# A change to a kernel

A Trainium2 kernel in raw Bass. Each change is traced through the code before it is run; then its result is given, and at the end why.

## The inputs

From the reference program:

~~~python
kernel_name = 'mk_prb_d2_jaxref_r8_93bf14'
~~~

The reference program's inputs, by name, type and shape:

~~~text
L0_attn_x: float32 [8, 256, 128]
L0_attn_Wq: float32 [128, 128]
L0_attn_bq: float32 [128]
L0_attn_Wk: float32 [128, 32]
L0_attn_bk: float32 [32]
L0_attn_Wv: float32 [128, 32]
L0_attn_bv: float32 [32]
L0_attn_Wo: float32 [128, 128]
L0_attn_bo: float32 [128]
L0_ffn_Wg: float32 [128, 8]
L0_ffn_w1: float32 [128, 512]
L0_ffn_w2: float32 [512, 128]
L1_attn_W_in: float32 [128, 512]
L1_attn_conv_w: float32 [256, 1, 4]
L1_attn_conv_b: float32 [256]
L1_attn_A_log: float32 [256, 16]
L1_attn_D: float32 [256]
L1_attn_W_x: float32 [256, 16]
L1_attn_W_dt: float32 [256, 256]
L1_attn_b_dt: float32 [256]
L1_attn_W_out: float32 [256, 128]
L1_ffn_w1_w: float32 [512, 128]
L1_ffn_w1_s: float32 [512]
L1_ffn_w2_w: float32 [512, 128]
L1_ffn_w2_s: float32 [512]
L1_ffn_h1_w: float32 [512, 512]
L1_ffn_h1_s: float32 [512]
L1_ffn_h2_w: float32 [512, 512]
L1_ffn_h2_s: float32 [512]
L1_ffn_w3_w: float32 [128, 512]
L1_ffn_w3_s: float32 [128]
~~~

## The kernel

This version passes the check below. Parts that the changes do not touch are left out, as marked.

~~~python
import math
from contextlib import ExitStack
import numpy as np
import concourse.bass as bass
from concourse import mybir
F32, BF16 = mybir.dt.float32, mybir.dt.bfloat16
ALU, ACT, AX = mybir.AluOpType, mybir.ActivationFunctionType, mybir.AxisListType
P = 128
NB, T = 8, 256
NT = NB * T // P
TPB = T // P
NH, NKV, HD = 16, 4, 8
G = NH // NKV
NE = 8
DFF = 512
KC = DFF // P
DI = 256
CI = DI // P
NS = 16
TAPS = 4
GT = 512
NG = NB * T // GT
GB = GT // T
GTT = GT // P
LN_EPS = 1e-5
F32_EPS = float(np.finfo(np.float32).eps)
Q_PART = [0, 0, 0, 1, 1, 2]
K_PART = [0, 1, 2, 0, 1, 0]
Q_RUNS = ((0, 3, 0, 0), (3, 5, 1, 1), (5, 6, 2, 3))
K_RUNS = ((5, 6, 0), (3, 5, 0), (0, 3, 0))
NPART = 3
ROWS = HD * len(Q_PART)
MROWS = ROWS + NPART
HALF = 64
VW = 32
PACKS = (
# ... lines 37 to 41 left out
    (("fh2", (KC, DFF)),))
def reached(eng, sem, b, per, k):
    v = b * per + k
    if isinstance(v, int) and v <= 0:
        return
    eng.wait_ge(sem, v)
def settled(eng, sem, v):
    eng.wait_ge(sem, v)
ORDERS = dict(
    sync="""x_in head x_in constants0 ffn_weights x_in put 3*put_keys 2*put fetch put 3*put_keys 2*put fetch stack
# ... lines 52 to 102 left out
def run_order(order, pieces):
    count = {name: 0 for name in pieces}
    for token in order.split():
        times, _, name = token.rpartition("*")
        for _ in range(int(times or 1)):
            pieces[name](count[name])
            count[name] += 1
VG = NKV * HD + NE
VS = VW // 2
NWARM = 16
NV = 4
KEYS = ((0,), (1, 2, 3), (4, 5, 6, 7))
X_AFTER = "- v0 x1 x2 q1 q2 v1 x6"
Q_AFTER = "x0 x3 x4 k2 v2 q4 v4 m4"
KEYS_AFTER = "x7"
V_AFTER = "q0 m0 m1 m2 m3 q7 v5 p3"
M_AFTER = "x5 q3 q5 p1 p2 v6 p4 m6"
T_AFTER = "v3 p0 q6 m5 v7 m7 p5 p6"
P_AFTER = "t0 t1 t2 t3 t4 t5 t6 t7"
F_AFTER = "- f0 f1 h1 h2 f4 h3 h4"
O_AFTER = "f2 h0 f3 f5 f6 f7 h5 h6"
H_AFTER = "o0 o1 o2 o3 o4 o5 o6 o7"
CST = []
for _n in (P, P, NKV * HD, VG, 1, 1, 1, NH):
    CST.append((CST[-1][1] if CST else 0, (CST[-1][1] if CST else 0) + _n))
W_CST = CST[-1][1]
def layer0(nc, sb, sem, banks, a, w, t, done):
    x_sb = sb("x_sb", [P, NT, P])
# ... lines 131 to 138 left out
    w1, w2 = w12[:, 0:DFF], w12[:, DFF:].rearrange("p (k n) -> p k n", k=KC)
    xnT = [t["xnT1"][:, b * T:(b + 1) * T] for b in range(NB)]
    xn = [sb(f"xn_{p}", [P, TPB, P]) for p in range(2)]
    wq, wk4, wkx = (t["head"][:, k * P:(k + 1) * P] for k in (1, 2, 3))
    q_all, kx = t["dt"][:, 0, 0, 0:T], t["dt"][:, 0, 0, T:2 * T]
    pt_more = t["hb"].rearrange("p s c n -> p (s c) n")
    k_own = t["hb"].rearrange("p s c (e n) -> p (s c) e n", e=2)
    bst, mv = sb("bst", [P, NT, 6]), sb("mv", [P, NT, 2])
    std, rstd, nmr = sb("std", [P, NT]), sb("rstd", [P, NT]), sb("nmr", [P, NT])
    srt, gex = sb("srt", [P, TPB, NE]), sb("gex", [P, TPB, NE])
    gd, g4, g2 = sb("gd", [P, TPB, NE]), sb("g4", [P, TPB, 4]), sb("g2", [P, TPB, 2])
    gz, gp2, gs = sb("gz", [P, TPB, 1]), sb("gp2", [P, TPB, 2]), sb("gs", [P, TPB, 1])
    grz, grm = sb("grz", [P, TPB, 1]), sb("grm", [P, TPB, 1])
    gm, gq, gate = sb("gm", [P, TPB, 1]), sb("gq", [P, TPB, 2]), sb("gate", [P, TPB, 1])
    warm_in = sb("warm_in", [P, 384], BF16)
    sb("spare", [P, 1442 - NT - P])
    pt = sb("pt", [P, 8, 512])
    k_st[1] = sb("k_st1", [HALF + MROWS, NKV, T], BF16)
    v_sb = [sb(f"v_sb{p}", [P, TPB, NKV, VS + VW]) for p in range(NV)]
    mx = sb("mx", [P, NH, TPB])
    negm, negm_rest = sb("negm", [TPB * NH, P]), sb("negm_rest", [TPB * NH, P])
    m_parts = sb("m_parts", [TPB * NH, NPART, P], BF16)
    o_sb = sb("o_sb", [P, 2, 512])
    on = sb("on", [P, TPB, P])
    oT = sb("oT", [P, T])
    rden = sb("rden", [P, 32])
    cst = sb("cst", [P, W_CST])
    wo, bo_bc, bv_bc, wvg, bq_c, bk_c, bkx_c, own = (cst[:, lo:hi] for lo, hi in CST)
    spark = sb("spark", [P, 1])
    ident, x1 = t["ident"], t["x1"]
    xb_sb = x1
    s_bank, st_bank = (banks[0], banks[1], banks[5]), (banks[2], banks[3], banks[6])
    bP, bX = banks[4], banks[7]
    half0, half1 = bX[:, 0:T], bX[:, T:2 * T]
    X_PARTS = ((0, TPB), (TPB, 4 * TPB), (4 * TPB, NT))
    ld_x = [sem(f"ld_x{k}") for k in range(len(X_PARTS))]
    ld_head, ld_cst, ld_ffn = (sem(n) for n in ("ld_head", "ld_cst", "ld_ffn"))
    warm_end = sem("warm_end")
    spark_ok, warm_ok, kx_ok, own_ok, sc0_ok = (
        sem(n) for n in ("spark_ok", "warm_ok", "kx_ok", "own_ok", "sc0_ok"))
    sc_ok, sc2_ok, stk_ok, mrow_ok = ([sem(f"{n}{p}") for p in range(2)]
                                      for n in ("sc_ok", "sc2_ok", "stk_ok", "mrow_ok"))
    kz_ok, fill_ok = sem("kz_ok"), sem("fill_ok")
    qa_ok = sem("qa_ok")
    init_p, xb_ok, nm0_ok = sem("init_p"), sem("xb_ok"), sem("nm0_ok")
    st_bn, st_mv, st_sd, st_rs = sem("st_bn"), sem("st_mv"), sem("st_sd"), sem("st_rs")
    k_ps, k_ok, k_split, kscr_ok, kx_ps = (sem(n) for n in ("k_ps", "k_ok", "k_split", "kscr_ok", "kx_ps"))
    (xn_ok, xnT_ps, xnT_ok, q_ps, q_ok, q_split, scr_ok, mT_ps, negm_ok, msplit,
     h_ps, h_ok, v_ps, v_ok, srt_ok, gex_ok, gch, f_ps, y_ok, s_ps, mx_ok, st_ps, p_ok, pv_ok,
     o_ok, ot_ps, rd_ok, on_ok, oT_ps, oT_ok, w_ps, x1_ok, gr_ok) = [
        sem(n) for n in (
            "xn_ok", "xnT_ps", "xnT_ok", "q_ps", "q_ok", "q_split", "scr_ok", "mT_ps",
            "negm_ok", "msplit", "h_ps", "h_ok", "v_ps", "v_ok", "srt_ok", "gex_ok", "gch",
            "f_ps", "y_ok", "s_ps", "mx_ok", "st_ps", "p_ok", "pv_ok", "o_ok", "ot_ps", "rd_ok",
            "on_ok", "oT_ps", "oT_ok", "w_ps", "x1_ok", "gr_ok")]
    done.update(xn_ok=xn_ok, xb_ok=xb_ok, v_ok=v_ok, srt_ok=srt_ok, stk_ok=stk_ok, p_ok=p_ok, on_ok=on_ok, o_ok=o_ok, x1_ok=x1_ok, ot_ps=ot_ps, st_ps=st_ps, pv_ok=pv_ok, mx_ok=mx_ok, y_ok=y_ok)
    NRUN = len(Q_RUNS)
    NMR = NPART
    NGC = 8
    LAST = NB - 1
    NS3 = LAST * NH
    def st(b, n):
        return st_bank[(b * NH + n) % 3 if b < LAST else 0]
    def prob(b, n):
        return pt[:, n % 8, :] if n < 8 or b == LAST else pt_more[:, n - 8, :]
    def score_bank(b, n):
        return s_bank[(b * NH + n) % 3 if b < LAST else (n + 1) % 2]
    def score_free(eng, b, n):
        if b < LAST:
            reached(eng, mx_ok, b, NH, n - 2)
        else:
            reached(eng, mx_ok, b, NH, n - 1 if n > 1 else (-2, 0)[n])
    def group_of(b):
        return next(j for j, batches in enumerate(KEYS) if b in batches)
    def key_bank(j):
        return half0 if j == 2 else st_bank[1][:, 0:T]
    EMPTIED = dict(x=((xnT_ok, 1),), q=((q_ok, 1),), k=((k_ok, 1),), v=((v_ok, 1), (srt_ok, TPB)), m=((negm_ok, 1),),
                   t=((oT_ok, 1),), p=((x1_ok, 1),), h=((on_ok, 1),), f=((y_ok, 1),), o=((o_ok, 1),))
    def emptied(eng, before, n):
        name = before.split()[n]
        if name == "-":
            return
        for signal, per in EMPTIED[name[0]]:
            eng.wait_ge(signal, per * (int(name[1:]) + 1))
        if name == "q0":
            eng.wait_ge(q_split, 1)
            eng.wait_ge(qa_ok, 1)
    def x_part(b):
        return next(k for k, (lo, hi) in enumerate(X_PARTS) if TPB * b < hi)
    def sync_pieces(eng):
        def scratch(b):
            return (a["q_scr"][b:b + 1].rearrange("o p c n -> (o p) c n"),
                    a["k_scr"][b:b + 1].rearrange("o p c n -> (o p) c n"))
        def put(n):
            b, k = n // NRUN, n % NRUN
            q_out, _ = scratch(b)
            c0, c1, pq, when = Q_RUNS[k]
            if b == 0 and when == 1:
                when = 2
            reached(eng, *((q_ok, b, 1, 1) if when == 0 else (q_split, b, 3, when)))
            eng.dma_start(q_out[:, c0:c1, :],
                          qk_parts[:, pq:pq + 1, 0:T].broadcast_to([P, c1 - c0, T])).then_inc(scr_ok, 16)
        def put_keys(n):
            j, k = n // NRUN, n % NRUN
            first, last = KEYS[j][0], KEYS[j][-1]
            k_out = a["k_scr"][first:last + 1].rearrange("o p c n -> (o p) c n")
            c0, c1, p0 = K_RUNS[k]
            when = (0, 2 if j == 0 else 1, 3)[k]
            reached(eng, *((k_ok, j, 1, 1) if when == 0 else (k_split, j, 3, when)))
            eng.dma_start(k_out[:, c0:c1, :], qk_parts[0:NKV * HD * len(KEYS[j]), p0:p0 + c1 - c0,
                                                       T:2 * T]).then_inc(kscr_ok, 16)
# ... lines 250 to 255 left out
            def k_rows(lo, hi):
                return eng.dma_start(k_st[b % 2][0:ROWS, lo:hi, :],
                                     k_out[lo * HD:hi * HD].rearrange("(h d) c n -> (d c) h n", d=HD))
            def q_rows(lo, hi):
                return eng.dma_start(q_st[b % 2][0:ROWS, lo:hi, :],
                                     q_out[lo * HD:hi * HD].rearrange("(h d) c n -> (d c) h n", d=HD))
# ... lines 262 to 274 left out
        def rows(n):
            b, p = n // NPART, n % NPART
            reached(eng, *((negm_ok, b, 1, 1) if p == 0 else (msplit, b, 3, (1, 3)[p - 1])))
            reached(eng, st_ps, b - 2, NH, NH)
            eng.dma_start(q_st[b % 2][HALF + ROWS + p:HALF + ROWS + p + 1, :, :].rearrange("o h n -> o (h n)"),
                          m_parts[:, p, :]).then_inc(mrow_ok[b % 2], 16)
        def stack(b):
            q_out, k_out = scratch(b)
            reached(eng, kscr_ok, group_of(b), 16 * NRUN, 16 * NRUN)
            reached(eng, scr_ok, b, 16 * NRUN, 16 * NRUN)
            reached(eng, st_ps, b - 2, NH, NH)
            if b < 2:
                eng.wait_ge(init_p, 2 + b)
            for dst, src in ((q_st, q_out), (k_st, k_out)):
                eng.dma_start(dst[b % 2][HALF:HALF + ROWS, :, :],
                              src.rearrange("(h d) c n -> (d c) h n", d=HD)).then_inc(stk_ok[b % 2], 16)
        def loads(n):
            b = 1 + n
            reached(eng, sc2_ok[b % 2], b // 2, 16, 16)
            dst, src = t["loads"][n]
            eng.dma_start(dst, src).then_inc(done["ld"][n], 16)
        def x_in(k):
            lo, hi = X_PARTS[k]
            eng.dma_start(x_sb[:, lo:hi, :], a["x"][:, lo:hi, :]).then_inc(ld_x[k], 16)
        def head(n):
            eng.dma_start(t["head"][:, :], a["head"]).then_inc(ld_head, 16)
        def constants0(n):
            eng.dma_start(cst[:, :], a["cst"]).then_inc(ld_cst, 16)
        def ffn_weights(n):
            eng.dma_start(w12[:, :], a["w12"]).then_inc(ld_ffn, 16)
        return dict(x_in=x_in, head=head, constants0=constants0, ffn_weights=ffn_weights, put=put, put_keys=put_keys, fetch=fetch, rows=rows,
                    stack=stack, loads=loads)
    def tensor_pieces(eng):
# ... lines 308 to 352 left out
        def pv(n):
            b, grp = n // 4, n % 4
            gp, kt = grp // 2, grp % 2
            reached(eng, p_ok, b, NH, 4 * grp + 4)
            if grp == 0:
                emptied(eng, O_AFTER, b)
                reached(eng, v_ok, b, 1, 1)
            at = VS * (1 - gp)
            for kv in range(NKV):
                last = mm(bP[kv * VW:(kv + 1) * VW, :], v_sb[b % NV][:, kt, kv, at:at + VW],
                          prob(b, 4 * grp + kv), start=(grp == 0), stop=(grp == 3))
            last.then_inc(pv_ok, 1)
        def heads(b):
            emptied(eng, H_AFTER, b)
            reached(eng, o_ok, b, 1, 1)
            for q in range(TPB):
                for g in range(2):
                    c = q * 2 + g
                    last = eng.transpose(bP[:, c * P:(c + 1) * P],
                                         o_sb[:, b % 2, g * T + q * P:g * T + (q + 1) * P], ident[:, :])
            last.then_inc(ot_ps, 1)
        def ffn_in(n):
            b, half = n // 2, n % 2
            if half == 0:
                eng.wait_ge(ld_ffn, 16)
                reached(eng, xnT_ok, b, 1, 1)
                emptied(eng, F_AFTER, b)
            else:
                reached(eng, h_ok, b, 2, 1)
            for j in range(2):
                c = 2 * half + j
                last = mm(bP[:, j * T:(j + 1) * T], w1[:, c * P:(c + 1) * P], xnT[b],
                          start=True, stop=True)
            last.then_inc(h_ps, 1)
        def ffn_out(b):
            reached(eng, h_ok, b, 2, 2)
            for q in range(TPB):
                for c in range(KC):
                    last = mm(bP[:, q * P:(q + 1) * P], hT[:, c, q * P:(q + 1) * P], w2[:, c, :],
                              start=(c == 0), stop=(c == KC - 1))
            last.then_inc(f_ps, 1)
        def back(b):
            reached(eng, on_ok, b, 1, 1)
            emptied(eng, T_AFTER, b)
            for q in range(TPB):
                last = eng.transpose(half1[:, q * P:(q + 1) * P], on[:, q, :], ident[:, :])
            last.then_inc(oT_ps, 1)
        def proj_out(b):
            reached(eng, oT_ok, b, 1, 1)
            emptied(eng, P_AFTER, b)
            for q in range(TPB):
                last = mm(half1[:, q * P:(q + 1) * P], oT[:, q * P:(q + 1) * P], wo[:, :],
                          start=True, stop=True)
            last.then_inc(w_ps, 1)
        def max_rows(b):
            reached(eng, mx_ok, b, NH, NH)
            emptied(eng, M_AFTER, b)
            eng.transpose(half1[0:TPB * NH, 0:P], mx[:, :, :].rearrange("p h q -> p (h q)"),
                          ident[:, :]).then_inc(mT_ps, 1)
        def v_gate(b):
            eng.wait_ge(ld_cst, 16)
            reached(eng, xnT_ok, b, 1, 1)
            emptied(eng, V_AFTER, b)
            for q in range(TPB):
                last = mm(half1[:, q * VG:(q + 1) * VG], xnT[b][:, q * P:(q + 1) * P], wvg[:, :],
                          start=True, stop=True)
            last.then_inc(v_ps, 1)
        def xn_transposes(b):
            eng.wait_ge(ld_head, 16)
            reached(eng, xn_ok, b, 1, 1)
            emptied(eng, X_AFTER, b)
            for q in range(TPB):
                last = eng.transpose(half0[:, q * P:(q + 1) * P], xn[b % 2][:, q, :], ident[:, :])
            last.then_inc(xnT_ps, 1)
        def warm(n):
            if n == 0:
                eng.wait_ge(warm_ok, 1)
            for _ in range(2):
                last = mm(st_bank[2][:, 0:256], warm_in[:, 0:P], warm_in[:, P:3 * P], start=True, stop=True)
            if n == NWARM - 1:
                last.then_inc(warm_end, 1)
        def project(b):
            reached(eng, xnT_ok, b, 1, 1)
            emptied(eng, Q_AFTER, b)
            mm(half0, wq[:, :], xnT[b], start=True, stop=True).then_inc(q_ps, 1)
            if b == 0:
                mm(st_bank[0][:, 0:T], wkx[:, :], xnT[b], start=True, stop=True).then_inc(kx_ps, 1)
        def project_keys(j):
            reached(eng, xnT_ok, KEYS[j][-1], 1, 1)
            if j == 1:
                eng.wait_ge(k_ok, 1)
                eng.wait_ge(k_split, 1)
            if j == 2:
                emptied(eng, KEYS_AFTER, 0)
            for i, b in enumerate(KEYS[j]):
                last = mm(key_bank(j)[32 * i:32 * i + 32, :], wk4[:, 0:NKV * HD], xnT[b], start=True, stop=True)
            last.then_inc(k_ps, 1)
        return dict(S=scores, A=attend_scores, pv=pv, heads=heads, ffn_in=ffn_in, ffn_out=ffn_out, back=back,
                    proj_out=proj_out, max_rows=max_rows, v_gate=v_gate, xn_transposes=xn_transposes,
                    project=project, project_keys=project_keys, warm=warm)
    def scalar_pieces(eng):
        act = eng.activation
        def roots(n):
            eng.wait_ge(spark_ok, 2)
            act(spark[:, :], spark[:, :], ACT.Sqrt)
        def deviation0(k):
            lo, hi = X_PARTS[k]
            eng.wait_ge(st_mv, k + 1)
            act(std[:, lo:hi], mv[:, lo:hi, 1], ACT.Sqrt, bias=t["eps"][:, 0:1]).then_inc(st_sd, 1)
        def normalised(b):
            eng.wait_ge(st_rs, 2 * x_part(b) + 2)
            if b == 1:
                eng.wait_ge(xn_ok, 1)
            reached(eng, xnT_ps, b - 2, 1, 1)
            for q in range(TPB):
                c = b * TPB + q
                last = act(xn[b % 2][:, q, :], x_sb[:, c, :], ACT.Identity, bias=nmr[:, c:c + 1], scale=rstd[:, c:c + 1])
            last.then_inc(xn_ok, 1)
        def o_out(b):
            reached(eng, pv_ok, b, 4, 4)
            reached(eng, ot_ps, b - 2, 1, 1)
            act(o_sb[:, b % 2, :], bP[:, :], ACT.Copy).then_inc(o_ok, 1)
        def xn_out(b):
            reached(eng, xnT_ps, b, 1, 1)
            act(xnT[b], half0, ACT.Copy).then_inc(xnT_ok, 1)
        def negated_maxima(b):
            reached(eng, mT_ps, b, 1, 1)
            reached(eng, msplit, b - 1, 3, 3)
            reached(eng, mrow_ok[(b - 1) % 2], (b - 1) // 2, 16 * NMR, 16 * NMR)
            act(m_parts[:, 0, :], half1[0:TPB * NH, 0:P], ACT.Copy, scale=-1.0)
            act(negm[:, :], half1[0:TPB * NH, 0:P], ACT.Copy, scale=-1.0).then_inc(negm_ok, 1)
        def relu(n):
            b, half = n // 2, n % 2
            reached(eng, h_ps, b, 2, half + 1)
            reached(eng, f_ps, b - 1, 1, 1)
            act(hT[:, 2 * half:2 * half + 2, :],
                bP[:, :].rearrange("p (c n) -> p c n", c=2), ACT.Relu).then_inc(h_ok, 1)
        def q_out(b):
            eng.wait_ge(ld_cst, 16)
            reached(eng, q_split, b - 1, 3, 3)
            reached(eng, scr_ok, b - 1, 16 * NRUN, 16 * NRUN)
            reached(eng, q_ps, b, 1, 1)
            if b == 0:
                eng.wait_ge(qa_ok, 1)
            if b > 0:
                act(qk[:, 0:T], half0, ACT.Identity, bias=bq_c[:, 0:1])
            act(qk_parts[:, 0, 0:T], half0, ACT.Identity, bias=bq_c[:, 0:1]).then_inc(q_ok, 1)
        def k_out(j):
            r = slice(0, NKV * HD * len(KEYS[j]))
            eng.wait_ge(ld_cst, 16)
            reached(eng, k_split, j - 1, 3, 3)
            reached(eng, kscr_ok, j - 1, 16 * NRUN, 16 * NRUN)
            reached(eng, k_ps, j, 1, 1)
            if j > 0:
                act(qk[r, T:2 * T], key_bank(j)[r, :], ACT.Identity, bias=bk_c[r, 0:1])
            act(qk_parts[r, 0, T:2 * T], key_bank(j)[r, :], ACT.Identity, bias=bk_c[r, 0:1]).then_inc(k_ok, 1)
        def wide_out(n):
            eng.wait_ge(ld_cst, 16)
            eng.wait_ge(kx_ps, 1)
            act(kx, st_bank[0][:, 0:T], ACT.Identity, bias=bkx_c[:, 0:1]).then_inc(kx_ok, 1)
        def own_keys(pair):
            if pair == 0:
                eng.wait_ge(kx_ok, 1)
            for e in range(2):
                last = act(k_own[:, pair, e, :], kx, ACT.Copy, scale=own[:, 2 * pair + e:2 * pair + e + 1])
            last.then_inc(own_ok, 1)
        def gate_exp(b):
            reached(eng, gch, b, NGC, 1)
            reached(eng, gch, b - 1, NGC, NGC)
            act(gex[:, :, :], gd[:, :, :], ACT.Exp).then_inc(gex_ok, 1)
        def probabilities(n):
            b, n = n // NH, n % NH
            reached(eng, st_ps, b, NH, n + 1)
            if n % 4 == 0:
                reached(eng, pv_ok, b - 1, 4, n // 4 + 1)
                if b == LAST and n >= 8:
                    reached(eng, pv_ok, b, 4, n // 4 - 1)
            act(prob(b, n), st(b, n)[:, :], ACT.Exp, scale=HD ** -0.5).then_inc(p_ok, 1)
        return dict(roots=roots, deviation0=deviation0, normalised=lambda n: normalised(n + 1), o_out=o_out, xn_out=xn_out, negated_maxima=negated_maxima,
                    relu=relu, q_out=q_out, k_out=k_out, gate_exp=gate_exp, wide_out=wide_out, own_keys=own_keys, E=probabilities)
    def vector_pieces(eng):
        def ones(n):
            eng.memset(spark[:, :], 1.0).then_inc(spark_ok, 1)
            eng.memset(t["eps"][:, :], LN_EPS).then_inc(spark_ok, 1)
            eng.memset(warm_in[:, :], 1.0).then_inc(warm_ok, 1)
        def clear_values(p):
            eng.memset(v_sb[p][:, :, :, :], 0.0).then_inc(done["dv"], 1)
            eng.wait_ge(done["dv"], 2 * p + 1)
            eng.memset(v_sb[p][:, :, :, VS + HD:VS + HD + 1], 1.0).then_inc(done["dv"], 1)
        def moments(k):
            lo, hi = X_PARTS[k]
            eng.wait_ge(ld_x[k], 16)
            for c in range(lo, hi):
                eng.bn_stats(bst[:, c, :], x_sb[:, c, :]).then_inc(st_bn, 1)
            eng.wait_ge(st_bn, hi)
            for c in range(lo, hi):
                last = eng.bn_aggr(mv[:, c, :], bst[:, c, :])
            last.then_inc(st_mv, 1)
        def inverse(k):
            lo, hi = X_PARTS[k]
            eng.wait_ge(st_sd, k + 1)
            eng.reciprocal(rstd[:, lo:hi], std[:, lo:hi]).then_inc(st_rs, 1 if k > 0 else 2)
            if k == len(X_PARTS) - 1:
                return
            if k == 0:
                eng.wait_ge(st_rs, 1)
                for c in range(lo, hi):
                    last = eng.tensor_scalar(xn[0][:, c, :], x_sb[:, c, :], mv[:, c, 0:1], rstd[:, c:c + 1],
                                             ALU.subtract, ALU.mult)
                last.then_inc(xn_ok, 1)
                return
            eng.wait_ge(st_rs, 2 * k + 1)
            eng.scalar_tensor_tensor(nmr[:, lo:hi], mv[:, lo:hi, 0], -1.0, rstd[:, lo:hi],
                                     ALU.mult, ALU.mult).then_inc(st_rs, 1)
        def maxima(n):
            b, n = n // NH, n % NH
            pair, q = n // TPB, n % TPB
            reached(eng, s_ps, b, NH, n + 1)
            if n == 0:
                reached(eng, mT_ps, b - 1, 1, 1)
            eng.tensor_reduce(mx[:, 2 * pair:2 * pair + 2, q], score_bank(b, n)[:, :].rearrange("p (h k) -> p h k", h=2),
                              AX.X, ALU.max).then_inc(mx_ok, 1)
        def heads(b):
            reached(eng, ot_ps, b, 1, 1)
            eng.reciprocal(rden[:, :].rearrange("p (s o) -> p s o", o=1),
                           bP[:, :].rearrange("p (s w) -> p s w", w=VS)[:, :, HD:HD + 1]).then_inc(rd_ok, 1)
            reached(eng, rd_ok, b, 1, 1)
            reached(eng, oT_ps, b - 1, 1, 1)
            v = bP[:, :].rearrange("p (q c e w) -> p q c e w", q=TPB, e=2, w=VS)
            r = rden[:, :].rearrange("p (q c e) -> p q c e", q=TPB, e=2)
            for e in range(2):
                last = eng.tensor_tensor(on[:, :, e * P // 2:(e + 1) * P // 2].rearrange("p q (c d) -> p q c d", d=HD),
                                         v[:, :, :, e, 0:HD],
                                         r[:, :, :, e:e + 1].broadcast_to([P, TPB, NH // 2, HD]), ALU.mult)
            last.then_inc(on_ok, 1)
        def v_out(b):
            if b < NV:
                eng.wait_ge(done["dv"], 2 * b + 2)
            if b == 0:
                eng.wait_ge(ld_cst, 16)
# ... lines 593 to 602 left out
        def back_out(b):
            reached(eng, oT_ps, b, 1, 1)
            reached(eng, w_ps, b - 1, 1, 1)
            eng.tensor_copy(oT[:, :], half1).then_inc(oT_ok, 1)
        def residual(b):
            reached(eng, w_ps, b, 1, 1)
            reached(eng, y_ok, b, 1, 1)
            c = b * TPB
            eng.tensor_tensor(x1[:, c:c + TPB, :], xb_sb[:, c:c + TPB, :],
                              half1.rearrange("p (q n) -> p q n", q=TPB), ALU.add).then_inc(x1_ok, 1)
            reached(eng, x1_ok, b, 1, 1)
            for q in range(TPB):
                eng.bn_stats(t["bst1"][:, c + q, :], x1[:, c + q, :]).then_inc(done["bn1"], 1)
        def gate_sum(b):
            reached(eng, gch, b, NGC, 4)
            eng.reciprocal(grz[:, :, :], gz[:, :, :]).then_inc(gr_ok, 1)
        def gate_norm(b):
            reached(eng, gch, b, NGC, 6)
            eng.tensor_scalar(gm[:, :, :], gs[:, :, :], F32_EPS, None, ALU.max).then_inc(gr_ok, 1)
            reached(eng, gr_ok, b, 3, 2)
            eng.reciprocal(grm[:, :, :], gm[:, :, :]).then_inc(gr_ok, 1)
        def gated(b):
            reached(eng, f_ps, b, 1, 1)
            reached(eng, gch, b, NGC, NGC)
            settled(eng, xb_ok, x_part(b) + 1)
            for q in range(TPB):
                row = xb_sb[:, b * TPB + q, :]
                last = eng.scalar_tensor_tensor(row, bP[:, q * P:(q + 1) * P], gate[:, q, 0:1], row,
                                                ALU.mult, ALU.add)
            last.then_inc(y_ok, 1)
        def clear_keys(n):
            reached(eng, st_ps, LAST - 2, NH, NH)
            eng.memset(k_st[1][HALF:HALF + ROWS, :, :], 0.0).then_inc(kz_ok, 1)
        def wide_q(n):
            eng.wait_ge(ld_cst, 16)
            eng.wait_ge(q_ps, 1)
            eng.tensor_scalar(q_all, half0, bq_c[:, 0:1], None, ALU.add).then_inc(qa_ok, 1)
        def first_split(n):
            r, c, src, bias, ready, parted = ((slice(0, P), slice(0, T), half0, bq_c, q_ok, q_split),
                                              (slice(0, NKV * HD), slice(T, 2 * T), key_bank(0), bk_c, k_ok, k_split))[n]
            eng.wait_ge(ready, 1)
            eng.scalar_tensor_tensor(qk_rest[r, c], src[r, :], bias[r, 0:1], qk_parts[r, 0, c],
                                     ALU.add, ALU.subtract).then_inc(parted, 1)
            eng.wait_ge(parted, 1)
            eng.tensor_copy(qk_parts[r, 1, c], qk_rest[r, c]).then_inc(parted, 1)
            eng.wait_ge(parted, 2)
            eng.tensor_tensor(qk_parts[r, 2, c], qk_rest[r, c], qk_parts[r, 1, c], ALU.subtract).then_inc(parted, 1)
        return dict(ones=ones, clear_values=clear_values, clear_keys=clear_keys, wide_q=wide_q, first_split=first_split, moments=moments, inverse=inverse, M=maxima, heads=heads, v_out=v_out,
                    back_out=back_out, residual=residual, gate_sum=gate_sum, gate_norm=gate_norm, gated=gated)
    def gpsimd_pieces(eng):
        TT = eng.tensor_tensor
        def ones(n):
            for p in range(2):
                eng.memset(k_st[p][:, :, :], 1.0).then_inc(init_p, 1)
            eng.wait_ge(init_p, 2)
            eng.memset(k_st[1][HALF // 2:HALF, :, :], 0.0).then_inc(init_p, 1)
            eng.wait_ge(init_p, 3)
        def shifted0(n):
            k = len(X_PARTS) - 1
            lo, hi = X_PARTS[k]
            eng.wait_ge(st_rs, 2 * k + 1)
            TT(nmr[:, lo:hi], mv[:, lo:hi, 0], rstd[:, lo:hi], ALU.mult).then_inc(nm0_ok, 1)
            eng.wait_ge(nm0_ok, 1)
            eng.tensor_scalar(nmr[:, lo:hi], nmr[:, lo:hi], -1.0, None, ALU.mult).then_inc(st_rs, 1)
        def biased(k):
            lo, hi = X_PARTS[k]
            eng.wait_ge(k_split, 3)
            eng.wait_ge(ld_x[k], 16)
            eng.wait_ge(ld_cst, 16)
            for c in range(lo, hi, TPB):
                last = TT(xb_sb[:, c:c + TPB, :], x_sb[:, c:c + TPB, :],
                          bo_bc[:, :].rearrange("p (o n) -> p o n", o=1).broadcast_to([P, TPB, P]), ALU.add)
            last.then_inc(xb_ok, 1)
        def split_q(b):
            c = slice(0, T)
            reached(eng, q_ok, b, 1, 1)
            TT(qk_parts[:, 1, c], qk[:, c], qk_parts[:, 0, c], ALU.subtract).then_inc(q_split, 1)
            TT(qk_rest[:, c], qk[:, c], qk_parts[:, 0, c], ALU.subtract).then_inc(q_split, 1)
            reached(eng, q_split, b, 3, 2)
            TT(qk_parts[:, 2, c], qk_rest[:, c], qk_parts[:, 1, c], ALU.subtract).then_inc(q_split, 1)
        def split_k(j):
            r, c = slice(0, NKV * HD * len(KEYS[j])), slice(T, 2 * T)
            reached(eng, k_ok, j, 1, 1)
            TT(qk_parts[r, 1, c], qk[r, c], qk_parts[r, 0, c], ALU.subtract).then_inc(k_split, 1)
            TT(qk_rest[r, c], qk[r, c], qk_parts[r, 0, c], ALU.subtract).then_inc(k_split, 1)
            reached(eng, k_split, j, 3, 2)
            TT(qk_parts[r, 2, c], qk_rest[r, c], qk_parts[r, 1, c], ALU.subtract).then_inc(k_split, 1)
        def gate_step(n):
            b, k = n // NGC, n % NGC
            reached(eng, gch, b, NGC, k)
            if k == 0:
                reached(eng, srt_ok, b, 2, 2)
                reached(eng, gex_ok, b - 1, 1, 1)
                TT(gd[:, :, :], srt[:, :, :], srt[:, :, 0:1].broadcast_to([P, TPB, NE]),
                   ALU.subtract).then_inc(gch, 1)
            if k == 1:
                reached(eng, gex_ok, b, 1, 1)
# ... lines 700 to 704 left out
            if k == 4:
                reached(eng, gr_ok, b, 3, 1)
                TT(gp2[:, :, :], gex[:, :, 0:2], grz[:, :, :].broadcast_to([P, TPB, 2]), ALU.mult).then_inc(gch, 1)
            if k == 5:
                TT(gs[:, :, :], gp2[:, :, 0:1], gp2[:, :, 1:2], ALU.add).then_inc(gch, 1)
            if k == 6:
                reached(eng, gr_ok, b, 3, 3)
                TT(gq[:, :, :], gp2[:, :, :], grm[:, :, :].broadcast_to([P, TPB, 2]), ALU.mult).then_inc(gch, 1)
            if k == 7:
                reached(eng, y_ok, b - 1, 1, 1)
                TT(gate[:, :, :], gq[:, :, 0:1], gq[:, :, 1:2], ALU.add).then_inc(gch, 1)
        def maxima_split(b):
            reached(eng, negm_ok, b, 1, 1)
            TT(m_parts[:, 1, :], negm[:, :], m_parts[:, 0, :], ALU.subtract).then_inc(msplit, 1)
            TT(negm_rest[:, :], negm[:, :], m_parts[:, 0, :], ALU.subtract).then_inc(msplit, 1)
            reached(eng, msplit, b, 3, 2)
            TT(m_parts[:, 2, :], negm_rest[:, :], m_parts[:, 1, :], ALU.subtract).then_inc(msplit, 1)
        return dict(ones=ones, biased=biased, shifted0=shifted0, split_q=lambda n: split_q(n + 1), split_k=lambda n: split_k(n + 1), G=gate_step, maxima_split=maxima_split)
    return dict(sync=sync_pieces, tensor=tensor_pieces, scalar=scalar_pieces, vector=vector_pieces,
                gpsimd=gpsimd_pieces)
NPAIR = 4
ND0, ND1, ND2 = 6, 17, 8
NRD = ND0 + ND1 + ND2
TANH_Z, TANH_X, TANH_FFN = (0, 1, 2, 3), (0, 1), (0,)
# ... lines 729 to 744 left out
def layer1(nc, sb, sem, banks, w, t, early, done, out):
    x1, ident, bst1 = t["x1"], t["ident"], t["bst1"]
    (win, wdt, wx, wout, w1, w2, h1, h2, w3) = (t[n] for n in
        ("win", "wdt", "wx", "wout", "f1", "f2", "fh1", "fh2", "f3"))
    mv, std, rstd, nega, wx_p, sel, xn, xnT, xc, xs, zs, acc, b_full, b_parts, dt, b_rest, b_cut = (
        early[n] for n in ("mv1", "std1", "rstd1", "nega", "wx_p", "sel", "xn1", "xnT1", "xc", "xs",
                           "zs", "acc", "b_full", "b_parts", "dt", "b_rest", "b_cut"))
# ... lines 752 to 759 left out
    def da(n):
        k = n % NRD
        if k < ND0:
            return early["da_0"][:, k, :, :]
        return da_1[:, k - ND0, :, :] if k < ND0 + ND1 else da_2[:, k - ND0 - ND1, :, :]
    pA, pB = banks[5], banks[6]
    NB1 = 8
    def f_bank(g, c):
        return banks[(0, 1)[c % 2] if g == 0 else (0, 1, 4, 7)[c]]
    def b_bank(g, s):
        return banks[3 if g == 0 and s < NB1 else 2 + s % 2]
# ... lines 771 to 777 left out
    NXB = 3
    NIA = 6
    NBS = 3
    NPI = 4
    PARTS = ((0, 2 * GTT), (2 * GTT, NT))
    EARLY_G = 2
    def z_done(eng, g, k):
        reached(eng, zm_ok if g in TANH_Z else z_ok, g, 2, k)
    def x_done(eng, g):
        reached(eng, xm_ok if g in TANH_X else xs_ok, g, 2, 2)
    def out_bank(g, q):
        return pA if g == NG - 1 and q >= GTT // 2 else pB
    def out_first(g, q):
        return GTT // 2 if out_bank(g, q) is pA else 0
    def out_last(g, q):
        return GTT // 2 - 1 if g == NG - 1 and q < GTT // 2 else GTT - 1
    def cols(g):
        return slice(g * GT, (g + 1) * GT)
    def sync_pieces(eng):
        def b_rows(g):
            b_mem = w["b_scr"][g:g + 1].rearrange("o r c -> (o r) c")
            reached(eng, bsp, g, NBS, NBS)
            eng.dma_start(b_mem, b_cut[:, :, :].rearrange("r p n -> r (p n)")).then_inc(b_put, 16)
            reached(eng, b_put, g, 16, 16)
            reached(eng, b_ps, g - 2, NS, NS)
            eng.dma_start(b_parts[:, g % 2, :].rearrange("r (j n) -> r j n", j=GTT),
                          b_mem.rearrange("(j s) (p n) -> (s p) j n", j=GTT, p=NPART)).then_inc(b_got, 16)
        def out_dma(g, h):
            reached(eng, o_ok, g, 2, h + 1)
            at = g * GTT + h * GTT // 2
            eng.dma_start(out[:, at:at + GTT // 2, :], x1[:, at:at + GTT // 2, :]).then_inc(out_ok, 16)
        def landed(n):
            eng.wait_ge(out_ok, 16 * 2 * NG)
        return dict(b_rows=b_rows, out=lambda n: out_dma(n // 2, n % 2), landed=landed)
    def tensor_pieces(eng):
        mm = eng.matmul
        def b_row(g, s):
            if s == 0:
                reached(eng, b_got, g, 16, 16)
                if g == 0:
                    settled(eng, done["p_ok"], (NB - 1) * NH)
            if g == 0 and s == NB1:
                settled(eng, done["p_ok"], NB * NH)
            reached(eng, scan, g, 2 * NS, 2 * s if g == 0 and s < NB1 else 2 * (s - 1))
            mm(b_bank(g, s)[:, :], sel[:, s, :], b_parts[:, g % 2, :], start=True, stop=True).then_inc(b_ps, 1)
        def ffn_first(g, c):
# ... lines 824 to 836 left out
            mm(fa[:, :], w1[:, c * P:(c + 1) * P], xnT[:, cols(g)], start=True, stop=True)
            mm(fb[:, :], w2[:, c * P:(c + 1) * P], xnT[:, cols(g)], start=True, stop=True).then_inc(l1_ps, 1)
        def second(g, n):
            c, half = n // 2, n % 2
            if half == 0:
                reached(eng, h0_ok, g, KC, KC)
                if g == 0:
                    eng.wait_ge(done["ld"][2], 16)
                    reached(eng, g2_ok, g, KC, c - 1)
            for k in range(2 * half, 2 * half + 2):
                last = mm(f_bank(g, c)[:, :], h1[:, k, c * P:(c + 1) * P], sil[:, k, :],
                          start=(k == 0), stop=(k == KC - 1))
            last.then_inc(l2_ps, 1)
        def third(g, n):
            c, half = n // 2, n % 2
            if half == 0:
                reached(eng, g2_ok, g, KC, KC)
                if g == 0:
                    eng.wait_ge(done["ld"][3], 16)
                    reached(eng, g3_ok, g, KC, c - 1)
            for k in range(2 * half, 2 * half + 2):
                last = mm(f_bank(g, c)[:, :], h2[:, k, c * P:(c + 1) * P], g2[:, k, :],
                          start=(k == 0), stop=(k == KC - 1))
            last.then_inc(l3_ps, 1)
        def x_transposes(g):
            reached(eng, xn_ok, g, 1, 1)
            if g > 0:
                reached(eng, dt_ok, g - 1, CI, 1)
            else:
                settled(eng, done["mx_ok"], (NB - 1) * NH)
            for q in range(GTT):
                last = eng.transpose(pA[:, q * P:(q + 1) * P], xn[:, g % 2, q, :], ident[:, :])
            last.then_inc(xT_ps, 1)
        def x_in(g, c):
            if c == 0:
                eng.wait_ge(done["ld"][0], 16)
                reached(eng, xT_ok, g, 1, 1)
            if c == 1:
                if g == 0:
                    settled(eng, done["p_ok"], (NB - 1) * NH)
                reached(eng, dt_ok, g - 1, CI, CI)
            if c >= 2:
                reached(eng, conv, g, 6, 3 * (c - 1))
            mm((pA, pB)[c % 2][:, :], win[:, c * P:(c + 1) * P], xnT[:, cols(g)], start=True,
               stop=True).then_inc(win_ps, 1)
        def b_in(g):
            x_done(eng, g)
            z_done(eng, g, 1)
            settled(eng, i_pool, NPI)
            for c in range(CI):
                for j in range(GTT):
                    last = mm(pA[32 * j:32 * j + 32, 0:P], wx_p[:, c, :], xs[:, g % 2, c, j * P:(j + 1) * P],
                              start=(c == 0), stop=(c == CI - 1))
            last.then_inc(bx_ps, 1)
        def step_in(g, c):
            if c == 0:
                reached(eng, bx_ok, g, 1, 1)
            else:
                z_done(eng, g, 2)
                reached(eng, o_ok, g - 2, 2, 2)
            for k in range(CI):
                last = mm((pA, pB)[c][:, :], wdt[:, k, c * P:(c + 1) * P], xs[:, g % 2, k, :],
                          start=(k == 0), stop=(k == CI - 1))
            last.then_inc(dt_ps, 1)
# ... lines 901 to 933 left out
    def scalar_pieces(eng):
        act = eng.activation
        def deviation(part):
            lo, hi = PARTS[part]
            eng.wait_ge(st_ok, part + 1)
            act(std[:, lo:hi], mv[:, lo:hi, 1], ACT.Sqrt, bias=t["eps"][:, 0:1]).then_inc(sd_ok, 1)
        def ffn_silu(g, c):
            reached(eng, l1_ps, g, KC, c + 1)
            reached(eng, l2_ps, g - 1, 2 * KC, 2 * KC)
            if g == 0:
                settled(eng, done["xn_ok"], NB)
                settled(eng, done["xb_ok"], NXB)
                settled(eng, i_act, NIA)
            func, scale = (ACT.Tanh, f1_half) if g in TANH_FFN else (ACT.Silu, t["f1s"])
            act(sil[:, c, :], f_bank(g, 2 * (c % 2))[:, :], func, scale=scale[:, c:c + 1]).then_inc(sil_ok, 1)
        def taps(g, c):
            reached(eng, win_ps, g, 4, c + 1)
            if g > 0:
                x_done(eng, g - 1)
            act(xc[:, c, :], (pA, pB)[c][:, :], ACT.Identity, bias=t["cb"][:, c:c + 1],
                scale=t["cw"][:, c, TAPS - 1:TAPS]).then_inc(cv_ok, 1)
        def gate_z(g, c):
            reached(eng, win_ps, g, 4, c + 3)
            reached(eng, y_ok, g - 2, CI, CI)
            if g in TANH_Z:
                last = act(zs[:, g % 2, c, :], (pA, pB)[c][:, :], ACT.Tanh, scale=0.5)
            else:
                last = act(zs[:, g % 2, c, :], (pA, pB)[c][:, :], ACT.Silu)
            last.then_inc(z_ok, 1)
        def gate_x(g, c):
            reached(eng, conv, g, 6, 3 * c + 3)
            reached(eng, dt_ps, g - 2, 2, 2)
            if g in TANH_X:
                last = act(xs[:, g % 2, c, :], xc[:, c, :], ACT.Tanh, scale=0.5)
            else:
                last = act(xs[:, g % 2, c, :], xc[:, c, :], ACT.Silu)
            last.then_inc(xs_ok, 1)
        def normalise(g):
            reached(eng, xT_ps, g - 2, 1, 1)
            eng.wait_ge(xn_ok, EARLY_G)
            eng.wait_ge(nm_ok, 2)
            for q in range(GTT):
                c = g * GTT + q
                last = act(xn[:, g % 2, q, :], x1[:, c, :], ACT.Identity, bias=nmean[:, c:c + 1], scale=rstd[:, c:c + 1])
            last.then_inc(xn_ok, 1)
        def x_out(g):
            reached(eng, xT_ps, g, 1, 1)
            act(xnT[:, cols(g)], pA[:, :], ACT.Copy).then_inc(xT_ok, 1)
        def b_in(g):
            reached(eng, bx_ps, g, 1, 1)
            reached(eng, bsp, g - 1, NBS, NBS)
            reached(eng, b_put, g - 1, 16, 16)
            scale = 0.5 if g in TANH_X else 1.0
            act(b_cut[:, 0, :], pA[:, 0:P], ACT.Copy, scale=scale)
            act(b_full[:, :], pA[:, 0:P], ACT.Copy, scale=scale).then_inc(bx_ok, 1)
        def step(g, c):
            reached(eng, dt_ps, g, 2, c + 1)
            reached(eng, da_ok, g - 2, 2 * NS, 2 * NS)
            act(dt[:, g % 2, c, :], (pA, pB)[c][:, :], ACT.Softplus, bias=t["bdt"][:, c:c + 1],
                scale=0.5 if g in TANH_X else 1.0).then_inc(dt_ok, 1)
        def gelu_mid(g, c):
            reached(eng, l2_ps, g, 2 * KC, 2 * c + 2)
            reached(eng, l3_ps, g - 1, 2 * KC, 2 * KC)
            if g == 0:
                settled(eng, done["mx_ok"], NB * NH)
                settled(eng, done["st_ps"], NB * NH)
            act(g2[:, c, :], f_bank(g, c)[:, :], ACT.Gelu, scale=t["h1s"][:, c:c + 1]).then_inc(g2_ok, 1)
        def gelu_last(g, c):
            reached(eng, l3_ps, g, 2 * KC, 2 * c + 2)
            reached(eng, o_ps, g - 1, 2, 2)
            if g == 0:
                settled(eng, done["pv_ok"], 4 * NB)
            act(g3[:, c, :], f_bank(g, c)[:, :], ACT.Gelu, scale=t["h2s"][:, c:c + 1]).then_inc(g3_ok, 1)
# ... lines 1007 to 1019 left out
        def decay_rates(n):
            eng.wait_ge(done["ld"][0], 16)
            act(nega[:, :, :], t["alog"][:, :, :], ACT.Exp).then_inc(i_act, 1)
            eng.wait_ge(i_act, 1)
            act(nega[:, :, :], nega[:, :, :], ACT.Copy, scale=-1.0).then_inc(i_act, 1)
            act(d_half[:, :], t["D"][:, :], ACT.Copy, scale=0.5).then_inc(i_act, 1)
            eng.wait_ge(done["ld"][1], 16)
            act(f1_half[:, :], t["f1s"][:, :], ACT.Copy, scale=0.5).then_inc(i_act, 1)
            act(wout_half[:, :, :], wout[:, :, :], ACT.Copy, scale=0.5).then_inc(i_act, 1)
            eng.wait_ge(i_act, 4)
            for k in range(KC):
# ... lines 1031 to 1038 left out
    def vector_pieces(eng):
        STT = eng.scalar_tensor_tensor
        def ffn_mul(g, c):
            reached(eng, sil_ok, g, KC, c + 1)
            fa, fb = f_bank(g, 2 * (c % 2)), f_bank(g, 2 * (c % 2) + 1)
            if g in TANH_FFN:
                settled(eng, i_act, NIA)
                STT(sil[:, c, :], sil[:, c, :], 1.0, fa[:, :], ALU.add, ALU.mult).then_inc(t1_ok, 1)
                reached(eng, t1_ok, g, KC, c + 1)
            f2 = f12_half if g in TANH_FFN else t["f2s"]
            STT(sil[:, c, :], fb[:, :], f2[:, c:c + 1], sil[:, c, :], ALU.mult, ALU.mult).then_inc(h0_ok, 1)
        def z_mul(g, c):
            reached(eng, z_ok, g, 2, c + 1)
            STT(zs[:, g % 2, c, :], zs[:, g % 2, c, :], 1.0, (pA, pB)[c][:, :], ALU.add, ALU.mult).then_inc(zm_ok, 1)
        def x_mul(g, c):
            reached(eng, xs_ok, g, 2, c + 1)
            STT(xs[:, g % 2, c, :], xs[:, g % 2, c, :], 1.0, xc[:, c, :], ALU.add, ALU.mult).then_inc(xm_ok, 1)
        def other_taps(g, c):
            acc_v = xc[:, c, :].rearrange("p (b n) -> p b n", b=GB)
            src_v = (pA, pB)[c][:, :].rearrange("p (b n) -> p b n", b=GB)
            reached(eng, cv_ok, g, 2, c + 1)
            for k in range(1, TAPS):
                if k > 1:
                    reached(eng, conv, g, 6, 3 * c + k - 1)
                STT(acc_v[:, :, k:T], src_v[:, :, 0:T - k], t["cw"][:, c, TAPS - 1 - k:TAPS - k],
                    acc_v[:, :, k:T], ALU.mult, ALU.add).then_inc(conv, 1)
        def statistics(part):
            lo, hi = PARTS[part]
            eng.wait_ge(done["bn1"], hi)
            for c in range(lo, hi):
                last = eng.bn_aggr(mv[:, c, :], bst1[:, c, :])
            last.then_inc(st_ok, 1)
        def inverse(part):
            lo, hi = PARTS[part]
            eng.wait_ge(sd_ok, part + 1)
            eng.reciprocal(rstd[:, lo:hi], std[:, lo:hi]).then_inc(rs_ok, 1)
        def early_normalise(g):
            eng.wait_ge(rs_ok, 1)
            for q in range(GTT):
                c = g * GTT + q
                last = eng.tensor_scalar(xn[:, g % 2, q, :], x1[:, c, :], mv[:, c, 0:1], rstd[:, c:c + 1],
                                         ALU.subtract, ALU.mult)
            last.then_inc(xn_ok, 1)
        def scans(g, s):
            reached(eng, b_ps, g, NS, s + 1)
            reached(eng, add_ok, g, 2 * NS, 2 * (s + 1 - NPAIR))
            if g == 0 and s == 0:
                settled(eng, done["pv_ok"], 4 * (NB - 1))
            for c in range(CI):
                n = 2 * NS * g + CI * s + c
                reached(eng, da_ok, 0, 1, n + 1)
                eng.tensor_tensor_scan(hb[:, s % NPAIR, c, :],
                                       da(n).rearrange("p b n -> p (b n)"),
                                       b_bank(g, s)[:, :], 0.0, ALU.mult, ALU.add).then_inc(scan, 1)
        def residual(g, h):
            reached(eng, o_ps, g, 2, h + 1 if g == NG - 1 else 2)
            at = g * GTT + h * GTT // 2
            half = x1[:, at:at + GTT // 2, :]
            eng.tensor_tensor(half, half, out_bank(g, 2 * h)[:, h * GT // 2:(h + 1) * GT // 2].rearrange("p (q n) -> p q n", q=GTT // 2),
                              ALU.add).then_inc(o_ok, 1)
# ... lines 1099 to 1117 left out
    def gpsimd_pieces(eng):
        TT = eng.tensor_tensor
        def shifted(part):
            lo, hi = PARTS[part]
            eng.wait_ge(rs_ok, part + 1)
            TT(nmean[:, lo:hi], mv[:, lo:hi, 0], rstd[:, lo:hi], ALU.mult).then_inc(nm_ok, 1)
            eng.wait_ge(nm_ok, 1)
            eng.tensor_scalar(nmean[:, lo:hi], nmean[:, lo:hi], -1.0, None, ALU.mult).then_inc(nm_ok, 1)
        def start_acc(g, c):
            x_done(eng, g)
            reached(eng, y_ok, g - 2, CI, CI)
            settled(eng, i_act, NIA)
            d = d_half if g in TANH_X else t["D"]
            TT(acc[:, g % 2, c, :], xs[:, g % 2, c, :], d[:, c:c + 1].broadcast_to([P, GT]), ALU.mult).then_inc(acc_in, 1)
        def add(g, n):
            s, c = n // CI, n % CI
            reached(eng, scan, g, 2 * NS, n + 1)
            if n == 0:
                reached(eng, acc_in, g, CI, CI)
            reached(eng, add_ok, g, 2 * NS, n - 1)
            TT(acc[:, g % 2, c, :], acc[:, g % 2, c, :], hb[:, s % NPAIR, c, :], ALU.add).then_inc(add_ok, 1)
        def gated(g, c):
            reached(eng, add_ok, g, 2 * NS, 2 * NS - 1 + c)
            z_done(eng, g, c + 1)
            reached(eng, oy_ps, g - 1, 1, 1)
            if g == 0:
                settled(eng, done["ot_ps"], NB)
            TT(y[:, c, :], acc[:, g % 2, c, :], zs[:, g % 2, c, :], ALU.mult).then_inc(y_ok, 1)
        def split(g):
            reached(eng, bx_ok, g, 1, 1)
            reached(eng, b_put, g - 1, 16, 16)
            TT(b_rest[:, :], b_full[:, :], b_cut[:, 0, :], ALU.subtract).then_inc(bsp, 1)
            reached(eng, bsp, g, NBS, 1)
            eng.tensor_copy(b_cut[:, 1, :], b_rest[:, :]).then_inc(bsp, 1)
            reached(eng, bsp, g, NBS, 2)
            TT(b_cut[:, 2, :], b_rest[:, :], b_cut[:, 1, :], ALU.subtract).then_inc(bsp, 1)
        def constants(n):
            eng.wait_ge(done["ld"][0], 16)
            eng.wait_ge(done["ld"][1], 16)
            eng.memset(wx_p[:, :, :], 0.0).then_inc(i_pool, 1)
            eng.wait_ge(i_pool, 1)
            eng.tensor_copy(wx_p[:, :, 0:NS], wx[:, :, :]).then_inc(i_pool, 1)
            eng.tensor_copy(sel[:, :, :], t["pick"][0:NPART * 32, :].rearrange("p (s o) -> p s o", o=1)
                            .broadcast_to([NPART * 32, NS, P])).then_inc(i_pool, 1)
            eng.tensor_tensor(w3[:, :, :], w3[:, :, :],
                              t["w3s_bc"][:, :].rearrange("p (o n) -> p o n", o=1).broadcast_to([P, KC, P]),
                              ALU.mult).then_inc(i_pool, 1)
        return dict(constants=constants, split=split, shifted=lambda n: shifted(1), start=lambda n: start_acc(n // CI, n % CI), add=lambda n: add(n // (2 * NS), n % (2 * NS)),
                    y=lambda n: gated(n // CI, n % CI))
    return dict(sync=sync_pieces, tensor=tensor_pieces, scalar=scalar_pieces, vector=vector_pieces,
                gpsimd=gpsimd_pieces)
def program(nc, w, scr, out):
    ctx = ExitStack()
    with ctx:
        def sb(name, shape, dt=F32):
            return ctx.enter_context(nc.sbuf_tensor(name, shape, dt))
        def sem(name):
            return ctx.enter_context(nc.semaphore(name))
# ... lines 1176 to 1192 left out
        banks = [ctx.enter_context(nc.psum_tensor(f"bank{i}", [P, 512], F32)) for i in range(8)]
        early = early_buffers(sb)
        t["hb"], t["dt"], t["xnT1"] = early["hb"], early["dt"], early["xnT1"]
        with ExitStack() as only0:
            pieces0 = layer0(nc, lambda name, shape, dt=F32: only0.enter_context(
                nc.sbuf_tensor(name, shape, dt)), sem, banks, a, w, t, done)
# ... lines 1199 to 1201 left out
            def run(eng, name=name):
                run_order(ORDERS[name], pieces0[name](eng) | pieces1[name](eng))
            {"sync": block.sync, "tensor": block.tensor, "scalar": block.scalar, "vector": block.vector,
             "gpsimd": block.gpsimd}[name](run)
def kernel(**inputs):
# ... lines 1207 to 1216 left out
    def rows(v):
        return v.reshape(-1, P, v.shape[-1]).transpose(1, 0, 2).reshape(P, -1)
    def column(v):
        return v.reshape(-1, P).T
    def every(v):
        return _np.broadcast_to(v, (P, v.size))
    eye = _np.eye(P, dtype=_np.float32)
    pick = _np.pad(_np.repeat(_np.eye(32, NS, dtype=_np.float32), NPART, axis=0), ((0, P - 32 * NPART), (0, 0)))
    parts = dict(
        win=l1["W_in"], wdt=rows(l1["W_dt"]), wx=rows(l1["W_x"]), wout=rows(l1["W_out"]),
        cw=rows(l1["conv_w"].reshape(DI, TAPS)), cb=column(l1["conv_b"]), alog=rows(l1["A_log"]),
        D=column(l1["D"]), bdt=column(l1["b_dt"]), f1=l1["ffn_w1_w"].T, f2=l1["ffn_w2_w"].T,
# ... lines 1229 to 1235 left out
    host["cst"] = _np.concatenate([l0["Wo"], every(l0["bo"]), every(l0["bv"]), l0["Wv"], l0["ffn_Wg"],
                                   column(l0["bq"]), _np.tile(l0["bk"], 4)[:, None],
# ... lines 1238 to 1242 left out
    for n, v in host.items():
        arrays[f"in_{n}"] = v
        w[n] = nc.dram_tensor(f"in_{n}", v.shape, _mybir.dt.from_np(v.dtype), kind="ExternalInput").ap()
    scr = {n: nc.dram_tensor(f"{n}_scr", (NB, h * HD, len(Q_PART), T), _mybir.dt.bfloat16, kind="Internal").ap()
           for n, h in (("q", NH), ("k", NKV))}
    w["b_scr"] = nc.dram_tensor("b_scr", (NG, P, NPART * P), _mybir.dt.bfloat16, kind="Internal").ap()
    out = nc.dram_tensor("out", (P, NT, P), _mybir.dt.float32, kind="ExternalOutput").ap()
# ... lines 1250 to 1253 left out
~~~

## The check

Each version is built for the chip and then run in the instruction-level simulator with its race detector on. The run must end, and the outputs must be finite and agree with the reference within bounds. A version can fail by a data race, a semaphore race, a deadlock, NaN or inf, wrong values, a read of memory that it has not written, or a refusal by the build. The simulator fills memory that was never written with NaN and refuses most reads of bytes that still belong to an earlier tile. The race detector takes semaphore waits and drains, with what follows from them, as order. Queue order serves between TensorE's matmuls and transposes, except in the row-tile case below; on another engine it does not order a compute instruction's write after an earlier compute instruction's read, whatever the distance. It also counts as data races, when nothing orders them, two engines on one PSUM bank and 32-partition quadrant, reads included; two matmuls from different row tiles of one tiling mode into one bank and quadrant; and two Pool instructions in which different Q7 cores both read or both write the same 16 partitions, the cores being counted from each operand's start partition. A wait on an engine's compute instruction covers its earlier compute instructions. Most reads of SBUF or PSUM bytes last written under another tensor's name are refused, padding included.

## Change 1, to the kernel above

~~~diff
--- before.py
+++ after.py
@@ -179,6 +179,7 @@
     sc_ok, sc2_ok, stk_ok, mrow_ok = ([sem(f"{n}{p}") for p in range(2)]
                                       for n in ("sc_ok", "sc2_ok", "stk_ok", "mrow_ok"))
     kz_ok, fill_ok = sem("kz_ok"), sem("fill_ok")
+    xn_first, xnT_first = sem("xn_first"), sem("xnT_first")
     qa_ok = sem("qa_ok")
     init_p, xb_ok, nm0_ok = sem("init_p"), sem("xb_ok"), sem("nm0_ok")
     st_bn, st_mv, st_sd, st_rs = sem("st_bn"), sem("st_mv"), sem("st_sd"), sem("st_rs")
@@ -419,6 +420,12 @@
             last.then_inc(v_ps, 1)
         def xn_transposes(b):
             eng.wait_ge(ld_head, 16)
+            if b == 0:
+                eng.wait_ge(xn_first, 1)
+                eng.transpose(half0[:, 0:P], xn[0][:, 0, :], ident[:, :]).then_inc(xnT_first, 1)
+                eng.wait_ge(xn_ok, 1)
+                eng.transpose(half0[:, P:2 * P], xn[0][:, 1, :], ident[:, :]).then_inc(xnT_ps, 1)
+                return
             reached(eng, xn_ok, b, 1, 1)
             emptied(eng, X_AFTER, b)
             for q in range(TPB):
@@ -473,6 +480,12 @@
             reached(eng, ot_ps, b - 2, 1, 1)
             act(o_sb[:, b % 2, :], bP[:, :], ACT.Copy).then_inc(o_ok, 1)
         def xn_out(b):
+            if b == 0:
+                eng.wait_ge(xnT_first, 1)
+                act(xnT[0][:, 0:P], half0[:, 0:P], ACT.Copy)
+                eng.wait_ge(xnT_ps, 1)
+                act(xnT[0][:, P:2 * P], half0[:, P:2 * P], ACT.Copy).then_inc(xnT_ok, 1)
+                return
             reached(eng, xnT_ps, b, 1, 1)
             act(xnT[b], half0, ACT.Copy).then_inc(xnT_ok, 1)
         def negated_maxima(b):
@@ -557,9 +570,8 @@
             if k == 0:
                 eng.wait_ge(st_rs, 1)
                 for c in range(lo, hi):
-                    last = eng.tensor_scalar(xn[0][:, c, :], x_sb[:, c, :], mv[:, c, 0:1], rstd[:, c:c + 1],
-                                             ALU.subtract, ALU.mult)
-                last.then_inc(xn_ok, 1)
+                    eng.tensor_scalar(xn[0][:, c, :], x_sb[:, c, :], mv[:, c, 0:1], rstd[:, c:c + 1],
+                                      ALU.subtract, ALU.mult).then_inc(xn_first if c < hi - 1 else xn_ok, 1)
                 return
             eng.wait_ge(st_rs, 2 * k + 1)
             eng.scalar_tensor_tensor(nmr[:, lo:hi], mv[:, lo:hi, 0], -1.0, rstd[:, lo:hi],
~~~

### Trace

1. Hunks in order.
   - Hunk 1 creates two semaphores in `layer0`: `xn_first` and `xnT_first`.
   - Hunk 2 gives `xn_transposes(0)` on TensorE its own body. It has a transpose into `half0[:, 0:P]` that increments `xnT_first`, a wait on `xn_ok`, and a transpose into `half0[:, P:2 * P]` that increments `xnT_ps`.
   - Hunk 3 gives `xn_out(0)` on ScalarE its own body. It has two copies of `half0`, one per 128 columns, into `xnT[0]`. The first waits for `xnT_first`, the second for `xnT_ps`.
   - Hunk 4 changes `inverse(0)` on VectorE, so that each `tensor_scalar` into `xn[0]` increments `xn_first` or `xn_ok`.

2. Hunk 1, space and counts. The tuple of names unpacked in `layer0` holds 33 semaphores, and the other printed ones there bring it to about 68. Two more take no SBUF. The total of `layer1` and `program` is partly left out, and the Trainium skill gives 256 per NeuronCore. The printed numbers are far below that, so nothing printed points to a refusal. Neither new name is reused elsewhere in the printed code.

3. Hunk 4, the producer. `X_PARTS[0]` is `(0, TPB)` with TPB = 256 // 128 = 2, so the loop runs c = 0 and c = 1.
   - c = 0: `c < hi - 1` is 0 < 1, so the increment goes to `xn_first`, which becomes 1.
   - c = 1: 1 < 1 is false, so the increment goes to `xn_ok`, which becomes 1.
   The inputs are `x_sb`, `mv` and `rstd`. The wait `eng.wait_ge(st_rs, 1)` after the reciprocal remains, and `moments(0)` completed before `st_sd` could rise. Does any later count of `xn_ok` shift? It still gains one in this piece. `normalised(1)` still has `if b == 1: eng.wait_ge(xn_ok, 1)` before it adds the second, so values 1 and 2 come from fixed increments. The hunk closes.

4. Hunk 2, the first transpose's inputs. `ident` belongs to the head load as far as the printed lines suggest, and `eng.wait_ge(ld_head, 16)` stays above the branch. `xn[0][:, 0, :]` is written by the c = 0 instruction, which completes before `xn_first` reaches 1. The second transpose reads `xn[0][:, 1, :]`, written by c = 1, behind `eng.wait_ge(xn_ok, 1)`. Both operands are fp32 [128, 128], and the outputs are fp32 PSUM columns 0 to 127 and 128 to 255. The shapes are those of the old loop with q = 0 and q = 1, so legality holds.

5. Hunk 2, the dropped guards. The branch skips `reached(eng, xn_ok, b, 1, 1)`, which at b = 0 asked for 1, and the same wait is now placed before the second transpose. It also skips `emptied(eng, X_AFTER, b)`. The first entry of `X_AFTER` is "-", for which `emptied` returns at once. No ordering against earlier users of bank 7 is lost.

6. Hunk 3, values. The first copy reads `half0[:, 0:P]` after `xnT_first` reaches 1, so the transpose has completed. The second reads `half0[:, P:2 * P]` after `xnT_ps` reaches 1. Are both halves covered by `xnT_ok`? The increment sits on the second copy, and the check states that a wait on an engine's compute instruction covers its earlier compute instructions. Consumers such as `project(0)` therefore receive all 256 columns. `xnT[0]` is `t["xnT1"][:, 0:256]`, the same name as before. The values close as correct.

7. Do the new waits form a cycle? VectorE raises `xn_first` and `xn_ok` without waiting for TensorE or ScalarE after `st_sd`. TensorE then needs only those two and the head load. ScalarE needs `xnT_first` and `xnT_ps`, both from TensorE. The order lines are left out, but the new edges run from VectorE to TensorE to ScalarE, in the direction that the old waits had. No new cycle shows.

8. Now the bank. `half0` is `bX[:, 0:T]` and `bX` is `banks[7]`, a [128, 512] fp32 tensor, so each partition holds one 2 KiB bank. Columns 0 to 127 and columns 128 to 255 are both in bank 7, and both transposes cover all four 32-partition quadrants. Does anything order ScalarE's first copy against TensorE's second transpose?
   - TensorE: `eng.transpose(half0[:, 0:P], ...).then_inc(xnT_first, 1)`, then `eng.wait_ge(xn_ok, 1)`, then the write of `half0[:, P:2 * P]`.
   - ScalarE: `eng.wait_ge(xnT_first, 1)`, then `act(xnT[0][:, 0:P], half0[:, 0:P], ACT.Copy)`, which reads bank 7, then `eng.wait_ge(xnT_ps, 1)`.
   For the copy to precede the second write, TensorE would have to wait on something ScalarE raises after the copy. Its only wait there is `xn_ok` at 1, which comes from VectorE's c = 1 `tensor_scalar`. That instruction depends on `st_rs`, on the reciprocal and on the `st_sd` of `deviation0(0)`, not on the copy. The first copy carries no increment at all.

9. Could the other direction hold, with the second transpose always before the first copy? The copy waits only for `xnT_first`, which rises at the end of the first transpose. If `normalised(1)` stands before `xn_out(0)` in the left-out scalar order, ScalarE has already seen `xn_ok` at 1. That still says only that VectorE finished c = 1, not that TensorE finished the second transpose. The wait on `xnT_ps` stands after the copy, too late. Neither direction is ordered.

10. Does disjointness of columns help? The Trainium skill's page "PSUM — Partial Sum Buffer" says that a TensorE write and a ScalarE read in one bank and quadrant collide even at disjoint columns, that the hardware does not arbitrate, and that such accesses must be guarded by bank and quadrant, not by address. The check counts two engines on one bank and quadrant as a race, reads included. The old code had one `xnT_ps` after both transposes, so the read began only after both writes. The split removes that order for its first half.

11. The remaining place: later users of bank 7. `project(0)` writes `half0` behind `reached(eng, xnT_ok, b, 1, 1)`, which follows the second copy and thereby the first. `v_gate(0)` waits for `xnT_ok` too. These stay ordered.

12. Weighing. Values, counts and waits for progress all hold. The one fault is the pair of ScalarE's first copy and TensorE's second transpose, both on bank 7 in all four quadrants, with no wait in either direction. It arises in the first batch. The forecast is a data race in the form of a PSUM bank conflict, met near the start of the run.

Verdict before the run: it fails with a data race (chance of passing: 4 in 100).

### Result

The version failed with a data race.

~~~text
PsumBankConflict: PSUM bank conflict (core 0): Activation READ(bank7) and the earlier PE WRITE(bank7) both use PSUM bank 7, partitions 0-31, and nothing orders them: the earlier instruction is PE instruction #20 and engine Activation is only synchronized with PE instructions through #19.
Prior Instruction I-342 :  PE Matmult wait:S[xn_ok]>=1 out=[dt.float32@bank7_set+128:[[512, 128], [1, 128]]] in=[dt.float32@head_set:[[512, 128], [1, 128]], dt.float32@xn_0_set+128:[[256, 128], [1, 128]]] start_tensor_calc=True stop_tensor_calc=True is_transpose=True tile_size=(128, 128) tile_position=(0, 0)  update:S[xnT_ps]++1
Current Instruction I-2230 : ACT Activation wait:S[xnT_first]>=1 out=[dt.float32@xnT1_set:[[2048, 128], [1, 128]]] in=[dt.float32@bank7_set:[[512, 128], [1, 128]], 0, 1, 0] func=ActivationFunctionType.Copy 
~~~

## Trying a fix

Step 8 found it: ACT I-2230, waiting only for `xnT_first`, reads bank 7 while PE #20 (I-342), waiting for `xn_ok`, writes it from column 128. The halves need separate banks. `bP` is idle until `ffn_in(0)`; a wait for the copy instead would serialise what the change overlaps.

~~~diff
--- before.py
+++ after.py
@@ -425,5 +425,5 @@
                 eng.transpose(half0[:, 0:P], xn[0][:, 0, :], ident[:, :]).then_inc(xnT_first, 1)
                 eng.wait_ge(xn_ok, 1)
-                eng.transpose(half0[:, P:2 * P], xn[0][:, 1, :], ident[:, :]).then_inc(xnT_ps, 1)
+                eng.transpose(bP[:, 0:P], xn[0][:, 1, :], ident[:, :]).then_inc(xnT_ps, 1)
                 return
             reached(eng, xn_ok, b, 1, 1)
@@ -485,5 +485,5 @@
                 act(xnT[0][:, 0:P], half0[:, 0:P], ACT.Copy)
                 eng.wait_ge(xnT_ps, 1)
-                act(xnT[0][:, P:2 * P], half0[:, P:2 * P], ACT.Copy).then_inc(xnT_ok, 1)
+                act(xnT[0][:, P:2 * P], bP[:, 0:P], ACT.Copy).then_inc(xnT_ok, 1)
                 return
             reached(eng, xnT_ps, b, 1, 1)
~~~

The second transpose now writes bank 4 while the first copy reads bank 7, and the second copy reads bank 4 behind `xnT_ps`. `ffn_in(0)`, the first printed user of `bP`, waits for `xnT_ok`, so that copy is over. No wait or count changes, so no deadlock is added. The remaining risk is an early user of bank 4 in a left-out line, which is unlikely. Chance of passing: 93 in 100.

The patched version passed the check.

The run confirms the patch for the check; the patched version was not run on a chip. It cures the fault, adds no order and keeps the overlap, using `bP` briefly. That `bP` is "idle until `ffn_in(0)`" guesses at left-out lines. "The halves need separate banks" is too strong: TensorE could wait for the first copy, which "would serialise" only the second transpose behind it, not VectorE's second `tensor_scalar`.

## Why change 1 failed

The rule that decides the case is in the Trainium skill's page "PSUM — Partial Sum Buffer": guard by bank and quadrant, not by address. Before the change one `xnT_ps`, raised after both transposes, stood before the only copy. The page's trn2 measurements show overlapping accesses of this kind raising `PSUM_COLLISION`, mostly with wrong data read. A chip would thus be harmed whenever the two overlap in time; the failing version was not run on one.

The trace in hindsight. The forecast was right. Step 8 decided it, step 9 closed the other direction, and step 10 rejected disjoint columns as a defence.

Recounted: 33 semaphores in the unpacked tuple and 35 others printed in `layer0` give 68; `X_PARTS[0]` gives c = 0 and 1; the first entry of `X_AFTER` is "-".

Step 7 on cycles and step 2 on the semaphore total rested partly on left-out lines. The patched version keeps the same waits and semaphores and passes, which settles both doubts for the check. The trace named no second fault, and the run showed none.

To carry over. When one completion signal over several PSUM writes is split so that a reader can start earlier, check whether the parts share a bank and quadrant; if so, a wait on the part being read does not order the read against the next part's write, even at disjoint columns.
